# A change to a kernel

A Trainium2 kernel in raw Bass. Each change is traced through the code before it is run; then its result is given, and at the end why.

## The inputs

From the reference program:

~~~python
kernel_name = 'mk_dlrm_tower_d1_rec_r8_4526d2'
~~~

The reference program's inputs, by name, type and shape:

~~~text
dense_ctx: float32 [512, 16]
ids: int32 [512, 32]
tbl_0: float32 [1250, 32]
tbl_1: float32 [1250, 32]
tbl_2: float32 [1250, 32]
tbl_3: float32 [125000, 32]
tbl_4: float32 [12500, 32]
tbl_5: float32 [1250, 32]
tbl_6: float32 [1000, 32]
tbl_7: float32 [12500, 32]
tbl_8: float32 [1250, 32]
tbl_9: float32 [1000, 32]
tbl_10: float32 [1250, 32]
tbl_11: float32 [125000, 32]
tbl_12: float32 [125000, 32]
tbl_13: float32 [1250, 32]
tbl_14: float32 [1250, 32]
tbl_15: float32 [1000, 32]
tbl_16: float32 [125000, 32]
tbl_17: float32 [125000, 32]
tbl_18: float32 [1250, 32]
tbl_19: float32 [1000, 32]
tbl_20: float32 [1250, 32]
tbl_21: float32 [1000, 32]
tbl_22: float32 [1000, 32]
tbl_23: float32 [12500, 32]
tbl_24: float32 [125000, 32]
tbl_25: float32 [1250, 32]
tbl_26: float32 [12500, 32]
tbl_27: float32 [1250, 32]
tbl_28: float32 [125000, 32]
tbl_29: float32 [1000, 32]
tbl_30: float32 [1000, 32]
tbl_31: float32 [1250, 32]
W_top1: float32 [272, 512]
b_top1: float32 [512]
W_top2: float32 [512, 256]
b_top2: float32 [256]
W_top3: float32 [256, 1]
L0_rec_filter_0: float32 [1, 1024, 128]
L0_rec_filter_1: float32 [1, 4096, 128]
~~~

## The kernel

This version passes the check below. Parts that the changes do not touch are left out, as marked.

~~~python
import concourse.bass as bass
from concourse import mybir
from contextlib import ExitStack
P = 128
BATCH, FIELDS, COLS, FEATS = 512, 32, 32, 128
BT = BATCH // P
J = 4
UPT = COLS // J
UNITS = BT * UPT
W = J * P
REP = P // FIELDS
CHUNKS = (FIELDS // 2) // REP
LAST = CHUNKS
PARTS = [(0, 2), (2, CHUNKS), (LAST, LAST + 1)]
# ... lines 15 to 19 left out
PICK_STEPS = [(g, k) for g, (per, _) in enumerate(PICKS) for k in range(per)]
RING = 4
HB = 4
SPT = FIELDS // HB
STEPS = J * SPT
SUMS = 2
YB = 6
TR = 2 * J
OWNERS = ["SVSVSVSV", "SVSVSVSV"]
# ... lines 29 to 35 stand in the diff
AT_PART, AT_PART_F0 = 5, 6
AT_HI5, AT_LO5, AT_HI, AT_LO, AT_Z1 = 10, 12, 20, 22, 23
AT_TRANSPOSE, AT_EVACUATE, AT_COPY = 17, 17, 0
# ... lines 39 to 44 stand in the diff
MAC0, SCALED0, SUMS0, FINISHED0 = YB * HB, YB * SUMS, TR, 1
def steps_of(who, q):
    if q < 0:
        return -sum(OWNER[i % STEPS] == who for i in range(q + 1, 0))
    return sum(OWNER[i % STEPS] == who for i in range(q + 1))
MACS_PU = HB * steps_of("V", STEPS - 1)
SCALED_PU = SUMS * steps_of("S", STEPS - 1)
def tree(n):
    sizes = []
    while n > 2:
        sizes.append((n, n // 2))
# ... lines 56 to 59 left out
def bank_before(q):
    n = UPT * STEPS
    return q - YB if q >= YB else max(x for x in range(n - YB, n) if x % YB == q) - n
def tower(nc, ids, tables, w1a, w1b, w1s, f1, eye, dense_t, wt1, bt1, wt2, bt2, wt3, out):
# ... lines 64 to 67 left out
    with ctx:
        def sb(name, shape, dt=f32):
            return ctx.enter_context(nc.sbuf_tensor(name, shape, dt))
        def sem(name):
            return ctx.enter_context(nc.semaphore(name))
        ids_all = sb("ids_all", [P, BT, FIELDS], i32)
        rows_tiles = [sb(f"rows{t}", [P, FIELDS, COLS]) for t in range(2)]
        rows = rows_tiles[0]
        x_tiles = [sb(f"x{t}", [P, UPT, J, FIELDS]) for t in range(2)]
        ident = sb("ident", [P, P])
        xt = sb("xt", [P, P])
        xt_dram = nc.dram_tensor("xt_dram", (2 * FIELDS, J, P), f32, kind="Internal").ap()
# ... lines 80 to 86 left out
        zq_hi = sb("zq_hi", [P, W], f32r)
        zq_lo = sb("zq_lo", [P, W], f32r)
        f0q_hi = sb("f0q_hi", [P, FEATS], f32r)
        f0q_lo = sb("f0q_lo", [P, FEATS], f32r)
        f1_hi = sb("f1_hi", [P, FIELDS * FEATS], f32r)
        f1_lo = sb("f1_lo", [P, FIELDS * FEATS], f32r)
        cur_hi = sb("cur_hi", [P, 2, W], f32r)
        cur_lo = sb("cur_lo", [P, 2, W], f32r)
        scaled = sb("scaled", [P, TR, ROWS, FEATS])
        sums = sb("sums", [P, 2, J, FEATS])
        scratch = scaled[:, :, :, :].rearrange("p t r n -> p (t r n)")
        f1_raw = scratch[:, 0:FIELDS * FEATS]
        fa, fb = [scratch[:, (FIELDS + o * CHUNKS) * FEATS:(FIELDS + (o + 1) * CHUNKS) * FEATS]
# ... lines 100 to 102 left out
        x_twice = scratch[:, first:first + J * 2 * FIELDS].rearrange("p (j f) -> p j f", j=J)
        x_turned = (scratch[:, first + J * 2 * FIELDS:first + J * 2 * FIELDS + (CHUNKS + 2) * W]
# ... lines 105 to 109 left out
        for per, fields in PICKS:
            size = len(fields) * per * COLS
            small.append(scratch[0:PV, picks_at:picks_at + size])
            picks_at += size
        n_picked = len(PICKED_FIELDS)
        homes = [b_flat, scratch[:, picks_at:], z[:, :, :].rearrange("p c n -> p (c n)")]
        for (per, fields), home in zip(PICKS, homes):
            size = 3 * len(fields) * per * COLS
            pieces.append(home[0:PV, 0:size // 2].bitcast(bf16).rearrange("p (r s d) -> p r s d", s=3, d=COLS))
        one_hot = scratch[:, TR * ROWS * FEATS - RING * W // 2:].bitcast(bf16).rearrange("p (r n) -> p r n", r=RING)
        diag = f1_lo[:, 0:n_picked * P].rearrange("p (i b) -> p i b", b=P)
# ... lines 121 to 124 left out
        ones = sb("ones", [P, P], f32r)
        row_of = sb("row_of", [P, sum(sorted({per for per, _ in PICKS}))], i32)
        row_of_f = sb("row_of_f", [P, sum(sorted({per for per, _ in PICKS}))])
        z1 = sb("z1", [P, J, P])
# ... lines 129 to 148 stand in the diff
        y_flat = [y[:, :, :].rearrange("p h n -> p (h n)") for y in y_ps]
        order = [(UPT * STEPS - YB + k) % YB for k in range(YB)]
        h1_ps, h2_ps = [[y_flat[bank] for bank in banks]
                        for banks in (order[:MLP1 // P], order[MLP1 // P:])]
# ... lines 153 to 156 left out
        mlp_in = sem("mlp_in")
        dense_cleared = sem("dense_cleared")
        dense_in = sem("dense_in")
# ... lines 160 to 177 left out
        permuted = sem("permuted")
# ... lines 179 to 184 left out
        xt_ready = sem("xt_ready")
        xt_stored = sem("xt_stored")
        a_loaded = sem("a_loaded")
        b_loaded = [sem(f"b{part}_loaded") for part in range(NP)]
# ... lines 189 to 195 left out
        cur_done = sem("cur_done")
# ... lines 197 to 199 left out
        z1_reduced = sem("z1_reduced")
# ... lines 201 to 203 left out
        pool_chain = sem("pool_chain")
        sums_done = sem("sums_done")
        last_sum_done = sem("last_sum_done")
        finished = sem("finished")
# ... lines 208 to 214 stand in the diff
        row_ready = sem("row_ready")
        row_copied = sem("row_copied")
        out_stored = sem("out_stored")
        block = ctx.enter_context(nc.Block())
        def batch_tiles(engine, body):
            for t in range(BT):
                body(t, t == BT - 1)
        ids_ps = [y_flat[g] for g in range(len(PICKS))]
        picked_ps = [y_flat[len(PICKS) + g][:, 0:len(fields) * 3 * COLS].rearrange("p (i s d) -> p i s d", s=3, d=COLS)
                     for g, (_, fields) in enumerate(PICKS)]
        first_of = [sum(len(fields) for _, fields in PICKS[:g]) for g in range(len(PICKS))]
        steps_to = [sum(per for per, _ in PICKS[:g + 1]) for g in range(len(PICKS))]
        def turn(copy, c):
            j0 = x_twice[:, :, 0:FIELDS]
            offset, step = (0, 0) if c < 0 else (FIELDS // 2, 0) if c == LAST else (REP * c, 1)
            src = bass.AP(j0.tensor, j0.offset + offset, [list(j0.ap[0]), [2 * FIELDS, J], [step, REP], [1, FIELDS]])
            return copy(x_turned[:, c + 1, :, :].rearrange("p j (g f) -> p j g f", g=REP), src)
        @block.sync
        def _(sp):
            sp.dma_start(ids_all[:, :, :], ids.rearrange("(t p) f -> p t f", p=P)).then_inc(ids_in, 16)
            sp.dma_start(ident[:, :], eye).then_inc(eye_in, 16)
            for g, (per, fields) in enumerate(PICKS):
                for i, h in enumerate(fields):
                    rows_of = tables[h].rearrange("(p k) d -> p (k d)", k=per)
                    for a, b in ((0, PV_MAIN), (PV_MAIN, PV)):
                        sp.dma_start(small[g][a:b, i * per * COLS:(i + 1) * per * COLS],
                                     rows_of[a:b, :]).then_inc(small_in[g], 16)
            sp.dma_start(fa[:, :, :], w1a).then_inc(f0_in, 16)
            sp.dma_start(fb[:, :, :], w1b).then_inc(f0_in, 16)
            sp.dma_start(f0s[:, :], w1s).then_inc(f0_in, 16)
            sp.dma_start(f1_raw.rearrange("m (h n) -> m h n", n=FEATS),
                         f1.rearrange("(h m) n -> m h n", m=FEATS)).then_inc(f1_in, 16)
            def spread(unit, first=False):
                here, stored, copied, made, loads_done = [v if first else sp.to_reg(v) for v in (
                    unit, unit * 32, unit - 1, unit * NP, unit * (16 * REP) - 16 * REP)]
                if not first:
                    sp.wait_ge(a_loaded, loads_done)
                    for part in range(NP):
                        sp.wait_ge(b_loaded[part], loads_done)
                sp.wait_ge(xt_ready, here)
                for half in range(2):
                    dst = xt_dram[half * FIELDS:(half + 1) * FIELDS, :, :]
                    sp.dma_start(bass.AP(dst.tensor, dst.offset, [[P, J], [W, FIELDS], [1, P]]),
                                 xt[:, :]).then_inc(xt_stored, 16)
                sp.wait_ge(xt_stored, stored)
                if not first:
                    sp.wait_ge(a_copied, copied)
                for g in range(REP):
                    src = xt_dram[0:FIELDS, :, :]
                    sp.dma_start(a_rows[g * FIELDS:(g + 1) * FIELDS, :],
                                 bass.AP(src.tensor, src.offset, [[W, FIELDS], [1, W]])).then_inc(a_loaded, 16)
                if not first:
                    sp.wait_ge(products, made)
                for part, (lo_c, hi_c) in enumerate(PARTS):
                    for g in range(REP):
                        group = slice(g * FIELDS, (g + 1) * FIELDS)
                        from_row = FIELDS // 2 if lo_c == LAST else REP * lo_c + g
                        src = xt_dram[from_row:from_row + FIELDS, :, :]
                        src = bass.AP(src.tensor, src.offset, [[W, FIELDS], [REP * W, hi_c - lo_c], [1, W]])
                        sp.dma_start(b_rows[group, lo_c:hi_c, :], src).then_inc(b_loaded[part], 16)
            spread(1, first=True)
            sp.wait_ge(dense_cleared, 2)
            for g in range(REP):
# ... lines 278 to 291 stand in the diff
        def _(pool):
            def gather(h, t):
                pool.indirect_dma_start(
                    out=rows_tiles[t % 2][:, h, :], out_offset=None, in_=tables[h],
                    in_offset=bass.IndirectOffsetOnAxis(ap=ids_all[:, t, h:h + 1], axis=0)).then_inc(gathered, 16)
            at = 0
            for per in sorted({per for per, _ in PICKS}):
                nc.gpsimd.iota(row_of[:, at:at + per], [[1, per]], base=0, channel_multiplier=per).then_inc(rows_counted, 1)
                at += per
# ... lines 301 to 309 left out
            def lower_part(unit):
                pool.wait_ge(zq_hi_done, unit)
                nc.gpsimd.tensor_tensor(zq_lo[:, :], z[:, 0, :], zq_hi[:, :].bitcast(f32),
                                        ALU.subtract).then_inc(zq_lo_done, 1)
            def add_up(unit, u, pair, tiles=2):
                last_step = (u * J + 2 * pair + tiles) * SPT - 1
                pool.wait_ge(scaled_done, (unit - u) * SCALED_PU + (SCALED0 + SUMS * steps_of("S", last_step)))
                pool.wait_ge(macs, (unit - u) * MACS_PU + (MAC0 + HB * steps_of("V", last_step)))
                first = (u % 2) * J + 2 * pair
                t = scaled[:, first:first + tiles, :, :]
                level = sum(len(x) for x in TREES[:pair])
                for n, half in TREES[pair]:
                    nc.gpsimd.tensor_tensor(t[:, :, 0:half, :], t[:, :, 0:half, :], t[:, :, n - half:n, :],
                                            ALU.add).then_inc(pool_chain, 1)
                    level += 1
                    if pair == 1 and n == TREES[1][0][0] and unit + 2 < UNITS:
                        lower_part(unit + 2)
                    pool.wait_ge(pool_chain, unit * LEVELS_PU + level)
                if pair == 0:
                    pool.wait_ge(finished, unit + 1)
                nc.gpsimd.tensor_tensor(sums[:, u % 2, 2 * pair:2 * pair + tiles, :], t[:, :, 0, :], t[:, :, 1, :],
                                        ALU.add).then_inc(sums_done, tiles)
            lower_part(1)
            def body(t, last):
                per_unit = GATHERS_FIRST if t == 0 else GATHERS
                h = GATHERS_AHEAD if t == 0 else sum(sum(n) for n in GATHERS[EARLY:])
                for u in range(UPT):
                    unit = t * UPT + u
                    if u == EARLY:
                        h = 0
# ... lines 340 to 345 stand in the diff
                                gather(h, to)
                                h += 1
            batch_tiles(pool, body)
        @block.tensor
        def _(pe):
            def transpose(unit, dg, need):
                pe.wait_ge(permuted, need)
                pe.wait_ge(products, unit * NP)
                pe.wait_ge(hi5_done, unit)
                pe.wait_ge(lo5_done, unit)
                nc.tensor.transpose(a_ps[:, 0:P], x_tiles[unit // UPT % 2][:, dg, :, :], ident[:, :]).then_inc(transposed, 1)
            def layer1(unit, c, first=False):
# ... lines 358 to 361 left out
                if c == 0 and not first:
                    pe.wait_ge(f0q_lo_done, 1)
                    pe.wait_ge(zq_hi_done, unit)
                    nc.tensor.matmul(cur_ps[:, :], f0q_hi[:, :], zq_hi[:, :], start=False, stop=False)
                    nc.tensor.matmul(cur_ps[:, :], f0q_lo[:, :], zq_hi[:, :], start=False, stop=False)
                    pe.wait_ge(zq_lo_done, unit)
                    nc.tensor.matmul(cur_ps[:, :], f0q_hi[:, :], zq_lo[:, :], start=False, stop=False)
                elif c < LAST:
                    part = [lo_c <= c < hi_c for lo_c, hi_c in PARTS].index(True)
                    pe.wait_ge(products, unit * NP + part + 1)
                    nc.tensor.matmul(cur_ps[:, :], f0[:, c, :], z[:, c, :],
                                     start=(c == (0 if first else 1)), stop=False)
                else:
                    pe.wait_ge(lo5_done, unit + 1)
                    nc.tensor.matmul(cur_ps[:, :], f0p[:, :], zp[:, :], start=False, stop=True).then_inc(cur_done, 1)
# ... lines 377 to 379 left out
            for g, (per, fields) in enumerate(PICKS):
# ... lines 381 to 383 left out
            for n, (g, k) in enumerate(PICK_STEPS):
# ... lines 385 to 388 left out
                for i in range(len(fields)):
                    last = nc.tensor.matmul(picked_ps[g][:, i, :, :].rearrange("p s d -> p (s d)"),
# ... lines 391 to 394 left out
                last.then_inc(picked, 1)
            pe.wait_ge(eye_in, 16)
            pe.wait_ge(joined, len(PICKS))
            for c in range(-1, CHUNKS + 1):
                by_act = c < CHUNKS - 1
                pe.wait_ge(turned[0] if by_act else turned[1], c + 2 if by_act else c - (CHUNKS - 2))
                dst = a_ps if c < 0 else y_flat[c]
                for j in range(J):
                    last = nc.tensor.transpose(dst[:, j * P:(j + 1) * P], x_turned[:, c + 1, j, :], ident[:, :])
                last.then_inc(first_transposed, 1)
                if c < 0:
                    pe.wait_ge(permuted, 1)
                    nc.tensor.transpose(y_flat[YB - 1][:, 0:P], x_tiles[0][:, 1, :, :], ident[:, :]).then_inc(first_transposed, 1)
# ... lines 408 to 411 left out
            pe.wait_ge(xt_ready, 1)
            pe.wait_ge(f1_split, 1)
            def body(t, last):
                for u in range(UPT):
                    unit = t * UPT + u
                    look, look2 = not (last and u == UPT - 1), not (last and u >= UPT - 2)
                    for q in range(STEPS):
                        j, c = q // SPT, q % SPT
# ... lines 420 to 425 stand in the diff
                            transpose(unit + 2, dg, 2 * ((unit + 2) // UPT) + (3 if first_part else 4))
                        if q == 0:
                            pe.wait_ge(hi_done, unit + 1)
                            pe.wait_ge(lo_done, unit + 1)
# ... lines 430 to 432 left out
                        if OWNER[before % STEPS] == "V":
                            pe.wait_ge(macs, t * (UPT * MACS_PU) + (MAC0 + HB * steps_of("V", before)))
                        else:
                            pe.wait_ge(scaled_done, t * (UPT * SCALED_PU) + (SCALED0 + SUMS * steps_of("S", before)))
                        bank = y_flat[step % YB]
                        cols = slice(c * W, (c + 1) * W)
                        hi = cur_hi[:, u % 2, j * P:(j + 1) * P]
                        lo = cur_lo[:, u % 2, j * P:(j + 1) * P]
                        nc.tensor.matmul(bank, hi, f1_hi[:, cols], start=True, stop=False)
# ... lines 442 to 490 stand in the diff
                act.wait_ge(transposed, unit - 1)
                act.wait_ge(xt_stored, unit * 32 - 32)
                nc.scalar.copy(xt[:, :], a_ps[:, 0:P]).then_inc(xt_ready, 1)
            def copy_a(unit):
                act.wait_ge(a_loaded, unit * (16 * REP))
                nc.scalar.copy(a_ps[:, :], a_rows[:, :]).then_inc(a_copied, 1)
            def upper_part(unit):
                act.wait_ge(products, unit * NP + 1)
                act.wait_ge(cur_done, unit)
                nc.scalar.copy(zq_hi[:, :], z[:, 0, :]).then_inc(zq_hi_done, 1)
            def hi5(unit):
                act.wait_ge(products, unit * NP + NP)
                nc.scalar.copy(zp[:, :], a_ps[:, :]).then_inc(hi5_done, 1)
            def hi(unit, parity):
                act.wait_ge(cur_done, unit + 1)
                nc.scalar.activation(cur_hi[:, parity, :], cur_ps[:, :], ACT.Relu).then_inc(hi_done, 1)
            def permute(a, b, t=0):
                nc.scalar.copy(x_tiles[t % 2][:, a:b, :, :].rearrange("p g j h -> p (g j) h"),
                               rows_tiles[t % 2][:, :, a * J:b * J].rearrange("p h d -> p d h")).then_inc(permuted, 1)
            def copy_low(g):
                act.wait_ge(picked, steps_to[g])
# ... lines 512 to 518 stand in the diff
            act.sem_inc(scaled_done, SCALED0)
            act.wait_ge(rows_counted, len({per for per, _ in PICKS}))
            nc.scalar.copy(row_of_f[:, :], row_of[:, :]).then_inc(picks_ready, 1)
            act.wait_ge(ids_in, 16)
            nc.scalar.copy(ids_f[:, :], ids_all[:, 0, :]).then_inc(picks_ready, 1)
            act.wait_ge(eye_in, 16)
            act.wait_ge(picks_ready, 2)
            for i in range(n_picked // 2):
                h = PICKED_FIELDS[i]
                nc.scalar.mul(diag[:, i, :], ident[:, :], ids_f[:, h:h + 1]).then_inc(diag_done[0], 1)
            for g in range(len(PICKS)):
# ... lines 530 to 532 left out
                for s, src in enumerate((upper, bytes_[:, :, :, 1], bytes_[:, :, :, 0])):
                    nc.scalar.copy(pieces[g][:, :, s, :], src).then_inc(cut, 1)
# ... lines 535 to 537 left out
            nc.scalar.copy(f1_hi[:, :], f1_raw).then_inc(f1_hi_done, 1)
# ... lines 539 to 541 left out
            for half in range(2):
                nc.scalar.copy(x_twice[:, :, half * FIELDS:(half + 1) * FIELDS],
                               rows[:, :, 0:J].rearrange("p h d -> p d h")).then_inc(doubled, 1)
            act.wait_ge(doubled, 2)
            for c in range(-1, CHUNKS - 1):
                if c == 0:
                    permute(1, 2)
                turn(nc.scalar.copy, c).then_inc(turned[0], 1)
                if c == 0:
                    act.wait_ge(first_transposed, 1)
                    nc.scalar.copy(a_first[:, :], a_ps[:, :]).then_inc(first_a, 1)
                    act.wait_ge(first_transposed, 2)
                    nc.scalar.copy(xt[:, :], y_flat[YB - 1][:, 0:P]).then_inc(xt_ready, 1)
# ... lines 555 to 558 left out
            def body(t, last):
                for u in range(UPT):
                    unit = t * UPT + u
                    look, look2 = not (last and u == UPT - 1), not (last and u >= UPT - 2)
                    for q in range(STEPS):
                        j, c = q // SPT, q % SPT
                        step = u * STEPS + q
                        if u == EARLY and not last and q in AT_PERMUTE:
                            half = AT_PERMUTE.index(q)
                            act.wait_ge(gathered, (t + 1) * (16 * FIELDS) + 16 * len(FIRST_GATHERS))
                            act.wait_ge(macs, t * UPT * MACS_PU + MAC0)
                            act.wait_ge(scaled_done, t * UPT * SCALED_PU + SCALED0)
                            permute(half * UPT // 2, (half + 1) * UPT // 2, t + 1)
                        if unit == 0 and q == AT_PERMUTE[0]:
                            permute(EARLY, UPT)
                        if look and q == AT_COPY:
                            copy_a(unit + 1)
                        if look2 and q == AT_EVACUATE:
                            evacuate(unit + 2)
                        if look and q == AT_PART:
# ... lines 579 to 585 stand in the diff
                        if OWNER[q] != "S":
                            continue
                        if c == 0:
                            act.wait_ge(sums_done, unit * J + (j + 1))
                        act.wait_ge(y_ready, t * (UPT * STEPS) + (step + 1))
                        row = HB * OWNER[j * SPT:q].count("S")
                        for r in range(HB):
                            h = c * HB + r
                            mul = nc.scalar.mul(scaled[:, (u % 2) * J + j, row + r, :],
                                                y_ps[step % YB][:, r, :], x_tiles[t % 2][:, u, j, h:h + 1])
# ... lines 596 to 613 stand in the diff
                n = 16 * REP
                lo_c, hi_c = PARTS[part]
                dve.wait_ge(b_loaded[part], unit * n)
                dve.wait_ge(a_copied, unit)
                if lo_c == LAST:
                    nc.vector.tensor_tensor(a_ps[:, :], a_ps[:, :], b_rows[:, LAST, :], ALU.mult).then_inc(products, 1)
                else:
                    a = a_ps[:, :]
# ... lines 622 to 624 left out
            def first_product(c):
                dve.wait_ge(first_a, 1)
                dve.wait_ge(first_transposed, c + 3)
                dst = a_ps[:, :] if c == LAST else z[:, c, :]
                made = nc.vector.tensor_tensor(dst, y_flat[c], a_first[:, :], ALU.mult)
                if any(c == hi_c - 1 for _, hi_c in PARTS):
                    made.then_inc(products, 1)
            def lo5(unit):
                half = slice(P // 2, P)
                dve.wait_ge(hi5_done, unit + 1)
                nc.vector.tensor_tensor(zp[half, :], a_ps[half, :], zp[half, :].bitcast(f32),
                                        ALU.subtract).then_inc(lo5_done, 1)
            def lo(unit, parity):
                dve.wait_ge(hi_done, unit + 1)
                nc.vector.scalar_tensor_tensor(cur_lo[:, parity, :], cur_ps[:, :], 0.0,
                                               cur_hi[:, parity, :].bitcast(f32), ALU.max,
                                               ALU.subtract).then_inc(lo_done, 1)
            def rest_of_dense(n):
                p_, raw, start, width = ((dense_p, dense_raw, 2 * FIELDS, 2 * FIELDS),
                                         (wt1_dp, wt1_d_raw, FIELDS, FIELDS),
                                         (wt1_dp, wt1_d_raw, 3 * FIELDS, FIELDS))[n]
                dve.wait_ge(dense_parted, 2)
                part = slice(start, start + width)
                nc.vector.tensor_tensor(p_[part, :], raw[part, :], p_[part, :].bitcast(f32),
                                        ALU.subtract).then_inc(dense_parted, 1)
            def add_z1(unit, u, t):
                flat = z1[:, :, :].rearrange("p j b -> p (j b)")
                if u == 0:
                    nc.vector.tensor_scalar(flat, cur_ps[:, :], 0.0, None, ALU.max).then_inc(z1_added, 1)
                else:
                    dve.wait_ge(z1_added, unit)
                    nc.vector.scalar_tensor_tensor(flat, cur_ps[:, :], 0.0, flat, ALU.max, ALU.add).then_inc(z1_added, 1)
                if u == UPT - 1:
                    dve.wait_ge(z1_added, unit + 1)
                    nc.vector.tensor_reduce(z1_all[:, bass.ts(t, P)], z1[:, :, :].rearrange("p j b -> p b j"),
                                            AX.X, ALU.add).then_inc(z1_reduced, 1)
            def finish(unit, parity, u, final=False):
# ... lines 662 to 666 left out
                else:
                    dve.wait_ge(finished, (unit + 1) + FINISHED0)
                    nc.vector.scalar_tensor_tensor(z2[:, :, :], sums[:, parity, :, :], 0.0, z2[:, :, :],
                                                   ALU.max, ALU.add).then_inc(finished, 1)
            def reduce_z2(unit, slot):
# ... lines 672 to 678 stand in the diff
            dve.wait_ge(eye_in, 16)
            nc.vector.tensor_scalar(ones[:, :], ident[:, :], 0.0, 1.0, ALU.mult, ALU.add).then_inc(ones_done, 1)
            dve.wait_ge(picks_ready, 2)
            for i in range(n_picked // 2, n_picked):
                h = PICKED_FIELDS[i]
                nc.vector.tensor_scalar(diag[:, i, :], ident[:, :], ids_f[:, h:h + 1], None,
                                        ALU.mult).then_inc(diag_done[1], 1)
            def join(g):
                mine = slice(first_of[g], first_of[g] + len(PICKS[g][1]))
                dve.wait_ge(low_copied, g + 1)
                nc.vector.scalar_tensor_tensor(low_word[:, mine, :], picked_ps[g][:, :, 1, :], 256.0, low[:, mine, :],
                                               ALU.mult, ALU.add).then_inc(low_joined, 1)
                dve.wait_ge(low_joined, g + 1)
                for i, h in enumerate(PICKS[g][1]):
                    done = nc.vector.tensor_tensor(rows[:, h, :].bitcast(i32), picked_ps[g][:, i, 0, :].bitcast(i32),
                                                   low_word[:, first_of[g] + i, :], ALU.bitwise_or)
                done.then_inc(joined, 1)
            widths = sorted({per for per, _ in PICKS})
            for n, (g, k) in enumerate(PICK_STEPS):
                per, fields = PICKS[g]
                size = len(fields) * P
                row = sum(w for w in widths if w < per) + k
# ... lines 701 to 703 left out
                nc.vector.tensor_scalar(one_hot[0:PV, n % RING, 0:size], ids_ps[g][0:PV, 0:size],
                                        row_of_f[0:PV, row:row + 1], None, ALU.is_equal).then_inc(one_hot_done, 1)
                if (g, k) == (1, PICKS[1][0] - 1):
                    dve.wait_ge(f0_in, 48)
                    nc.vector.tensor_tensor(f0[:, :, :], fa[:, :, :], fb[:, :, :], ALU.add).then_inc(f0_folded, 1)
# ... lines 709 to 712 left out
                    for r in (1, 3):
                        part = slice(r * FIELDS, (r + 1) * FIELDS)
                        nc.vector.tensor_tensor(f0p[part, :], f0s[part, :], f0p[part, :].bitcast(f32),
                                                ALU.subtract).then_inc(f0_parted, 1)
# ... lines 717 to 719 left out
            def rest_of_f1(half):
                cols = slice(half * FIELDS * FEATS // 2, (half + 1) * FIELDS * FEATS // 2)
                nc.vector.tensor_tensor(f1_lo[:, cols], f1_raw[:, cols], f1_hi[:, cols].bitcast(f32),
                                        ALU.subtract).then_inc(f1_split, 1)
# ... lines 724 to 732 left out
            def body(t, last):
                for u in range(UPT):
                    unit = t * UPT + u
                    look = not (last and u == UPT - 1)
                    for q in range(STEPS):
                        j, c = q // SPT, q % SPT
                        step = u * STEPS + q
                        if q == AT_FINISH:
                            finish(unit - 1, (u + 1) % 2, (u - 1) % UPT)
                            if u == 0:
                                reduce_z2(unit - 1, t)
                        if look and q in AT_PRODUCT:
                            product(unit + 1, AT_PRODUCT.index(q))
# ... lines 746 to 749 left out
                            nc.vector.tensor_copy(f0q_hi[:, :], f0[:, 0, :]).then_inc(f0q_hi_done, 1)
                        if unit == 0 and q == AT_PART_F0 + 4:
                            dve.wait_ge(f0q_hi_done, 1)
                            nc.vector.tensor_tensor(f0q_lo[:, :], f0[:, 0, :], f0q_hi[:, :].bitcast(f32),
# ... lines 754 to 759 stand in the diff
                            add_z1(unit + 1, (u + 1) % UPT, t)
                        if OWNER[q] != "V":
                            continue
                        start = "V" not in OWNER[j * SPT:q]
                        if start:
                            dve.wait_ge(scaled_done, t * (UPT * SCALED_PU)
                                        + (SCALED0 + SUMS * steps_of("S", u * STEPS + j * SPT - 1) + 1))
                        dve.wait_ge(y_ready, t * (UPT * STEPS) + (step + 1))
                        for r in range(HB):
                            h = c * HB + r
                            a = scaled[:, (u % 2) * J + j, r % SUMS, :]
                            if not (start and r < SUMS):
                                dve.wait_ge(macs, t * (UPT * MACS_PU)
                                            + (MAC0 + HB * steps_of("V", step - 1) + r - SUMS + 1))
                            nc.vector.scalar_tensor_tensor(a, y_ps[step % YB][:, r, :], x_tiles[t % 2][:, u, j, h:h + 1], a,
                                                           ALU.mult, ALU.add).then_inc(macs, 1)
            batch_tiles(dve, body)
            dve.wait_ge(scaled_done, SCALED0 + UNITS * SCALED_PU)
            dve.wait_ge(macs, MAC0 + UNITS * MACS_PU)
            last_rows = scaled[:, TR - 1, :, :].rearrange("p r n -> p n r")
            nc.vector.tensor_reduce(sums[:, (UNITS - 1) % 2, J - 1, :], last_rows, AX.X,
# ... lines 781 to 786 stand in the diff
    from concourse import mybir as _mybir
    from concourse.bass_utils import run_bass_kernel_spmd as _run
    nc = _bacc.Bacc("TRN2", target_bir_lowering=False, num_devices=1)
    arrays = {}
# ... lines 791 to 795 left out
    s = REP * _np.arange(CHUNKS)[None, :, None] + _np.arange(REP)[:, None, None]
# ... lines 797 to 799 left out
    pair_s = _np.tile(i * FIELDS + (i + FIELDS // 2) % FIELDS, REP)
    filter_0 = _np.asarray(inputs["L0_rec_filter_0"])[0]
    args = [
# ... lines 803 to 810 left out
        put("wt1", inputs["W_top1"]),
        put("bt1", _np.asarray(inputs["b_top1"]).reshape(MLP1 // P, P).T),
        put("wt2", inputs["W_top2"]),
        put("bt2", _np.asarray(inputs["b_top2"]).reshape(MLP2 // P, P).T),
        put("wt3", _np.asarray(inputs["W_top3"]).reshape(MLP2 // P, P).T),
    ]
    out = nc.dram_tensor("out", (BATCH, 1), _mybir.dt.float32, kind="ExternalOutput").ap()
# ... lines 818 to 820 left out
~~~

## The check

Each version is built for the chip and then run in the instruction-level simulator with its race detector on. The run must end, and the outputs must be finite and agree with the reference within bounds. A version can fail by a data race, a semaphore race, a deadlock, NaN or inf, wrong values, a read of memory that it has not written, or a refusal by the build. The simulator fills memory that was never written with NaN and refuses most reads of bytes that still belong to an earlier tile.

## Change 1, to the kernel above

~~~diff
--- before.py
+++ after.py
@@ -29,7 +29,7 @@
 OWNER = "".join(OWNERS[j // 2] for j in range(J))
 ROWS = max(o.count("S") for o in OWNERS) * HB
 MLP1, MLP2, DENSE = 512, 256, 16
-Z2_PARTS = [(0, BT - 1), (BT - 1, BT)]
+AHEAD = (BT - 1) * P
 AT_PERMUTE = [5, 12]
 AT_PRODUCT = [2, 5, 8]
 AT_LAYER1 = {9: 1, 11: 2, 13: 3, 16: 0, 18: LAST}
@@ -39,6 +39,9 @@
 AT_FINISH = 30
 AT_DENSE, AT_DENSE_REST = 24, 27
 EARLY = UPT - 2
+WEIGHTS_FROM = (BT - 1) * UPT
+AT_WT2, AT_WT1 = (UNITS - 3, (4, 14)), (UNITS - 2, (24, 28))
+AT_Z1_HI, AT_Z1_LO, AT_Z2T, AT_Z2T_HI, AT_Z2T_LO = 4, 8, 6, 12, 16
 GATHERS = [(2, 4), (2, 2), (2, 2), (2, 2), (2, 2), (2, 0), (2, 2), (2, 2)]
 GATHERS_AHEAD = 10
 GATHERS_FIRST = [(2, 2), (2, 2), (2, 2), (2, 2), (2, 2), (2, 0), (2, 2), (2, 2)]
@@ -129,20 +132,28 @@
         z2 = sb("z2", [P, J, FEATS])
         z1_all = sb("z1_all", [P, BT * P])
         z2_all = sb("z2_all", [P, BT + 1, FEATS])
-        z2_t = sb("z2_t", [P, BATCH])
+        z2_t = sb("z2_t", [P, P])
         dense_raw = sb("dense_raw", [P, BATCH])[:, :]
         wt1_d_raw = sb("wt1_d_raw", [P, MLP1])[:, :]
         dense_p = sb("dense_p", [P, BATCH], f32r)
         wt1_dp = sb("wt1_dp", [P, MLP1], f32r)
-        wt1_sb = sb("wt1_sb", [P, 2, MLP1])
-        wt2_sb = sb("wt2_sb", [P, MLP1 // P, MLP2])
+        wt2_hi = sb("wt2_hi", [P, MLP1 // P, MLP2], f32r)
+        wt2_lo = sb("wt2_lo", [P, MLP1 // P, MLP2], f32r)
+        wt1_hi = sb("wt1_hi", [P, 2, MLP1], f32r)
+        wt1_lo = [sb(f"wt1_lo{k}", [P, MLP1], f32r) for k in range(2)]
+        wt1_raw = rows_tiles[0][:, :, :].rearrange("p (k h) d -> p k (h d)", k=2)
+        wt2_raw = rows_tiles[1][:, :, :].rearrange("p (k h) d -> p k (h d)", k=MLP1 // P)
+        z1_hi, z1_lo = cur_hi[:, 0, :], cur_lo[:, 0, :]
+        z2t_hi, z2t_lo = [part[:, 0:AHEAD] for part in (zq_hi, zq_lo)]
         wt3_sb = sb("wt3_sb", [P, MLP2 // P])
-        bt1_sb = sb("bt1_sb", [P, MLP1 // P])
         bt2_sb = sb("bt2_sb", [P, MLP2 // P])
-        h1_size, h2_size = MLP1 // P * BATCH, MLP2 // P * BATCH
-        h1 = scratch[:, 0:h1_size].rearrange("p (k b) -> p k b", b=BATCH)
-        h2 = scratch[:, h1_size:h1_size + h2_size].rearrange("p (k b) -> p k b", b=BATCH)
-        y_row = scratch[0:1, h1_size + h2_size:h1_size + h2_size + BATCH]
+        h1_hi, h1_lo = [part[:, 0:MLP1 // P * AHEAD].rearrange("p (k b) -> p k b", b=AHEAD) for part in (f1_hi, f1_lo)]
+        at, late = 0, []
+        for blocks, width in ((MLP1 // P, P), (MLP1 // P, P), (MLP1 // P, P), (MLP2 // P, AHEAD), (MLP2 // P, P)):
+            late.append(scratch[:, at:at + blocks * width].rearrange("p (k b) -> p k b", b=width))
+            at += blocks * width
+        h1_part, h1_sum, h1_last, h2_ahead, h2_last = late
+        y_row = scratch[0:1, at:at + BATCH]
         y_ps = [ctx.enter_context(nc.psum_tensor(f"y_ps{i}", [P, HB, FEATS], f32)) for i in range(YB)]
         cur_ps = ctx.enter_context(nc.psum_tensor("cur_ps", [P, W], f32))
         a_ps = ctx.enter_context(nc.psum_tensor("a_ps", [P, W], f32))
@@ -208,7 +219,21 @@
         z2_reduced = sem("z2_reduced")
         z2t_ready = sem("z2t_ready")
         z2t_copied = sem("z2t_copied")
+        z2t_hi_done = sem("z2t_hi_done")
+        z2t_lo_done = sem("z2t_lo_done")
+        z1_hi_done = sem("z1_hi_done")
+        z1_lo_done = sem("z1_lo_done")
+        wt_in = sem("wt_in")
+        wt1_hi_done = sem("wt1_hi_done")
+        wt1_lo_done = sem("wt1_lo_done")
+        wt2_hi_done = sem("wt2_hi_done")
+        wt2_lo_done = sem("wt2_lo_done")
         h1_ready = sem("h1_ready")
+        h1_hi_done = sem("h1_hi_done")
+        h1_lo_done = sem("h1_lo_done")
+        h1_last_ready = sem("h1_last_ready")
+        h1_part_done = sem("h1_part_done")
+        h1_added = sem("h1_added")
         h1_done = sem("h1_done")
         h2_ready = sem("h2_ready")
         h2_done = sem("h2_done")
@@ -278,14 +303,20 @@
                 part = slice(g * FIELDS, g * FIELDS + DENSE)
                 sp.dma_start(dense_raw[part, :], dense_t).then_inc(dense_in, 16)
                 sp.dma_start(wt1_d_raw[part, :], wt1[2 * P:2 * P + DENSE, :]).then_inc(dense_in, 16)
-            sp.dma_start(wt1_sb[:, :, :], wt1[0:2 * P, :].rearrange("(k p) n -> p k n", p=P)).then_inc(mlp_in, 16)
-            sp.dma_start(wt2_sb[:, :, :], wt2.rearrange("(k p) n -> p k n", p=P)).then_inc(mlp_in, 16)
             sp.dma_start(wt3_sb[:, :], wt3).then_inc(mlp_in, 16)
-            sp.dma_start(bt1_sb[:, :], bt1).then_inc(mlp_in, 16)
             sp.dma_start(bt2_sb[:, :], bt2).then_inc(mlp_in, 16)
-            with sp.Fori(2, UNITS) as unit:
+            with sp.Fori(2, WEIGHTS_FROM) as unit:
                 spread(unit)
-            sp.wait_ge(row_copied, 1)
+            sp.wait_ge(permuted, 2 * BT + 2)
+            for g in range(2):
+                row = g * FIELDS + DENSE
+                sp.dma_start(wt1_d_raw[row:row + 1, :], bt1.rearrange("p (o m) -> o m p", o=1),
+                             allow_slow_non_contiguous=True).then_inc(dense_in, 16)
+            sp.dma_start(wt1_raw, wt1[0:2 * P, :].rearrange("(k p) n -> p k n", p=P)).then_inc(wt_in, 16)
+            sp.dma_start(wt2_raw, wt2.rearrange("(k p) n -> p k n", p=P)).then_inc(wt_in, 16)
+            with sp.Fori(WEIGHTS_FROM, UNITS) as unit:
+                spread(unit)
+            sp.wait_ge(row_copied, 2)
             sp.dma_start(out.rearrange("b o -> o b"), y_row).then_inc(out_stored, 16)
             sp.wait_ge(out_stored, 16)
         @block.gpsimd
@@ -340,6 +371,16 @@
                     to = t + 2 if u >= EARLY else t + 1
                     for pair in range(2):
                         add_up(unit, u, pair, tiles=1 if last and u == UPT - 1 and pair == 1 else 2)
+                        if last and pair == 1 and unit == AT_WT2[0]:
+                            pool.wait_ge(wt2_hi_done, 2)
+                            nc.gpsimd.tensor_tensor(wt2_lo[:, :, :], wt2_raw, wt2_hi[:, :, :].bitcast(f32),
+                                                    ALU.subtract).then_inc(wt2_lo_done, 1)
+                        if last and pair == 1 and unit == AT_WT1[0]:
+                            pool.wait_ge(wt1_hi_done, 2)
+                            pool.wait_ge(cur_done, UNITS)
+                            for k in range(2):
+                                nc.gpsimd.tensor_tensor(wt1_lo[k][:, :], wt1_raw[:, k, :], wt1_hi[:, k, :].bitcast(f32),
+                                                        ALU.subtract).then_inc(wt1_lo_done, 1)
                         if to < BT:
                             for _ in range(per_unit[u][pair]):
                                 pool.wait_ge(permuted, 2 * to + 2 if to > 1 else 3)
@@ -420,6 +461,11 @@
                         step = u * STEPS + q
                         if look and q in AT_LAYER1:
                             layer1(unit + 1, AT_LAYER1[q])
+                        if unit == UNITS - 1 and q == AT_Z2T:
+                            pe.wait_ge(z2_reduced, BT)
+                            for i in range(BT - 1):
+                                last_z2t = nc.tensor.transpose(a_ps[:, i * P:(i + 1) * P], z2_all[:, i + 1, :], ident[:, :])
+                            last_z2t.then_inc(z2t_ready, 1)
                         if look2 and q == AT_TRANSPOSE:
                             dg = (u + 2) % UPT
                             first_part = dg < (EARLY if unit + 2 < UPT else UPT // 2)
@@ -442,49 +488,58 @@
                         nc.tensor.matmul(bank, hi, f1_lo[:, cols], start=False, stop=False)
                         nc.tensor.matmul(bank, lo, f1_hi[:, cols], start=False, stop=True).then_inc(y_ready, 1)
             batch_tiles(pe, body)
-            pe.wait_ge(mlp_in, 16 * 5)
             pe.wait_ge(dense_parted, 5)
-            pe.wait_ge(z1_reduced, BT)
-            pe.wait_ge(xt_ready, UNITS - 1)
-            def transpose_z2(part):
-                lo_t, hi_t = Z2_PARTS[part]
-                pe.wait_ge(z2_reduced, hi_t + 1)
-                if part > 0:
-                    pe.wait_ge(z2t_copied, part)
-                for t in range(lo_t, hi_t):
-                    last = nc.tensor.transpose(a_ps[:, t * P:(t + 1) * P], z2_all[:, t + 1, :], ident[:, :])
-                last.then_inc(z2t_ready, 1)
-            transpose_z2(0)
+            pe.wait_ge(z1_lo_done, 1)
+            pe.wait_ge(wt1_lo_done, 2)
+            pe.wait_ge(z2t_lo_done, 1)
+            ahead, rest = slice(0, AHEAD), slice(AHEAD, BATCH)
             for m in range(MLP1 // P):
                 cols = slice(m * P, (m + 1) * P)
                 pe.wait_ge(macs, (BT - 1) * UPT * MACS_PU + MAC0 + HB * steps_of("V", UPT * STEPS - YB + m))
                 pe.wait_ge(scaled_done, (BT - 1) * UPT * SCALED_PU + SCALED0
                            + SUMS * steps_of("S", UPT * STEPS - YB + m))
-                nc.tensor.matmul(h1_ps[m], wt1_sb[:, 0, cols], z1_all[:, :], start=True, stop=False)
+                nc.tensor.matmul(h1_ps[m], wt1_hi[:, 0, cols], z1_hi, start=True, stop=False)
+                nc.tensor.matmul(h1_ps[m], wt1_lo[0][:, cols], z1_hi, start=False, stop=False)
+                nc.tensor.matmul(h1_ps[m], wt1_hi[:, 0, cols], z1_lo, start=False, stop=False)
                 nc.tensor.matmul(h1_ps[m], wt1_dp[:, cols], dense_p[:, :], start=False, stop=False)
-            for part, (lo_t, hi_t) in enumerate(Z2_PARTS):
-                b = slice(lo_t * P, hi_t * P)
-                if part > 0:
-                    transpose_z2(part)
-                pe.wait_ge(z2t_copied, part + 1)
-                for m in range(MLP1 // P):
-                    last = nc.tensor.matmul(h1_ps[m][:, b], wt1_sb[:, 1, m * P:(m + 1) * P], z2_t[:, b],
-                                            start=False, stop=(part == 1))
-                    if part == 1:
-                        last.then_inc(h1_ready, 1)
+                nc.tensor.matmul(h1_ps[m][:, ahead], wt1_hi[:, 1, cols], z2t_hi, start=False, stop=False)
+                nc.tensor.matmul(h1_ps[m][:, ahead], wt1_lo[1][:, cols], z2t_hi, start=False, stop=False)
+                nc.tensor.matmul(h1_ps[m][:, ahead], wt1_hi[:, 1, cols], z2t_lo, start=False, stop=True).then_inc(h1_ready, 1)
             pe.wait_ge(macs, MAC0 + UNITS * MACS_PU)
             pe.wait_ge(scaled_done, SCALED0 + UNITS * SCALED_PU)
+            pe.wait_ge(wt2_lo_done, 1)
+            for m in range(MLP2 // P):
+                cols = slice(m * P, (m + 1) * P)
+                for k in range(MLP1 // P):
+                    pe.wait_ge(h1_hi_done, k + 1)
+                    nc.tensor.matmul(h2_ps[m][:, ahead], wt2_hi[:, k, cols], h1_hi[:, k, :], start=(k == 0), stop=False)
+                    nc.tensor.matmul(h2_ps[m][:, ahead], wt2_lo[:, k, cols], h1_hi[:, k, :], start=False, stop=False)
+                if m == 0:
+                    pe.wait_ge(z2_reduced, BT + 1)
+                    nc.tensor.transpose(a_ps[:, rest], z2_all[:, BT, :], ident[:, :]).then_inc(z2t_ready, 1)
+            pe.wait_ge(z2t_copied, 1)
+            for m in range(MLP1 // P):
+                done = nc.tensor.matmul(a_ps[:, m * P:(m + 1) * P], wt1_raw[:, 1, m * P:(m + 1) * P], z2_t[:, :],
+                                        start=(m == 0), stop=(m == MLP1 // P - 1))
+            done.then_inc(h1_last_ready, 1)
+            for m in range(MLP2 // P):
+                for k in range(MLP1 // P):
+                    pe.wait_ge(h1_lo_done, k + 1)
+                    done = nc.tensor.matmul(h2_ps[m][:, ahead], wt2_hi[:, k, m * P:(m + 1) * P], h1_lo[:, k, :],
+                                            start=False, stop=(k == MLP1 // P - 1))
+                done.then_inc(h2_ready, 1)
             for m in range(MLP2 // P):
                 for k in range(MLP1 // P):
                     pe.wait_ge(h1_done, k + 1)
-                    last = nc.tensor.matmul(h2_ps[m], wt2_sb[:, k, m * P:(m + 1) * P], h1[:, k, :],
+                    done = nc.tensor.matmul(h1_ps[m][:, 0:P], wt2_raw[:, k, m * P:(m + 1) * P], h1_last[:, k, :],
                                             start=(k == 0), stop=(k == MLP1 // P - 1))
-                last.then_inc(h2_ready, 1)
-            for k in range(MLP2 // P):
-                pe.wait_ge(h2_done, k + 1)
-                last = nc.tensor.matmul(cur_ps[0:1, :], wt3_sb[:, k:k + 1], h2[:, k, :],
-                                        start=(k == 0), stop=(k == MLP2 // P - 1))
-            last.then_inc(row_ready, 1)
+                done.then_inc(h2_ready, 1)
+            pe.wait_ge(mlp_in, 16 * 2)
+            for part, (dst, h2) in enumerate(((cur_ps[0:1, ahead], h2_ahead), (a_ps[0:1, 0:P], h2_last))):
+                for k in range(MLP2 // P):
+                    pe.wait_ge(h2_done, part * (MLP2 // P) + k + 1)
+                    done = nc.tensor.matmul(dst, wt3_sb[:, k:k + 1], h2[:, k, :], start=(k == 0), stop=(k == MLP2 // P - 1))
+                done.then_inc(row_ready, 1)
         @block.scalar
         def _(act):
             def evacuate(unit):
@@ -512,7 +567,7 @@
                 nc.scalar.copy(low[:, first_of[g]:first_of[g] + len(PICKS[g][1]), :],
                                picked_ps[g][:, :, 2, :]).then_inc(low_copied, 1)
             def part_dense():
-                act.wait_ge(dense_in, 16 * 2 * REP)
+                act.wait_ge(dense_in, 16 * 2 * REP + 16 * 2)
                 nc.scalar.copy(dense_p[:, :], dense_raw).then_inc(dense_parted, 1)
                 nc.scalar.copy(wt1_dp[:, :], wt1_d_raw).then_inc(dense_parted, 1)
             act.preload_act_table(ACT.Relu)
@@ -579,7 +634,21 @@
                             upper_part(unit + 1)
                         if look and q == AT_HI5:
                             hi5(unit + 1)
-                        if unit == 1 and q == AT_DENSE:
+                        if unit == AT_WT2[0] and q in AT_WT2[1]:
+                            blocks = slice(2 * AT_WT2[1].index(q), 2 * AT_WT2[1].index(q) + 2)
+                            act.wait_ge(wt_in, 16 * 2)
+                            nc.scalar.copy(wt2_hi[:, blocks, :], wt2_raw[:, blocks, :]).then_inc(wt2_hi_done, 1)
+                        if unit == AT_WT1[0] and q in AT_WT1[1]:
+                            k = AT_WT1[1].index(q)
+                            act.wait_ge(wt_in, 16 * 2)
+                            nc.scalar.copy(wt1_hi[:, k, :], wt1_raw[:, k, :]).then_inc(wt1_hi_done, 1)
+                        if unit == UNITS - 1 and q == AT_Z1_HI:
+                            act.wait_ge(z1_reduced, BT)
+                            nc.scalar.copy(z1_hi, z1_all[:, :]).then_inc(z1_hi_done, 1)
+                        if unit == UNITS - 1 and q == AT_Z2T_HI:
+                            act.wait_ge(z2t_ready, 1)
+                            nc.scalar.copy(z2t_hi, a_ps[:, 0:AHEAD]).then_inc(z2t_hi_done, 1)
+                        if unit == WEIGHTS_FROM + 1 and q == AT_DENSE:
                             part_dense()
                         if look and q == AT_HI:
                             hi(unit + 1, (u + 1) % 2)
@@ -596,18 +665,27 @@
                             if (r + 1) % (HB // SUMS) == 0:
                                 mul.then_inc(scaled_done, 1)
             batch_tiles(act, body)
-            for part, (lo_t, hi_t) in enumerate(Z2_PARTS):
-                b = slice(lo_t * P, hi_t * P)
-                act.wait_ge(z2t_ready, part + 1)
-                nc.scalar.copy(z2_t[:, b], a_ps[:, b]).then_inc(z2t_copied, 1)
+            ahead, rest = slice(0, AHEAD), slice(AHEAD, BATCH)
             for m in range(MLP1 // P):
                 act.wait_ge(h1_ready, m + 1)
-                nc.scalar.activation(h1[:, m, :], h1_ps[m], ACT.Relu, bias=bt1_sb[:, m:m + 1]).then_inc(h1_done, 1)
+                nc.scalar.activation(h1_hi[:, m, :], h1_ps[m][:, ahead], ACT.Relu).then_inc(h1_hi_done, 1)
+                nc.scalar.copy(h1_part[:, m, :], h1_ps[m][:, rest]).then_inc(h1_part_done, 1)
+            act.wait_ge(z2t_ready, 2)
+            nc.scalar.copy(z2_t[:, :], a_ps[:, rest]).then_inc(z2t_copied, 1)
+            for m in range(MLP1 // P):
+                act.wait_ge(h1_added, m + 1)
+                nc.scalar.activation(h1_last[:, m, :], h1_sum[:, m, :], ACT.Relu).then_inc(h1_done, 1)
+            act.wait_ge(mlp_in, 16 * 2)
             for m in range(MLP2 // P):
                 act.wait_ge(h2_ready, m + 1)
-                nc.scalar.activation(h2[:, m, :], h2_ps[m], ACT.Relu, bias=bt2_sb[:, m:m + 1]).then_inc(h2_done, 1)
+                nc.scalar.activation(h2_ahead[:, m, :], h2_ps[m][:, ahead], ACT.Relu, bias=bt2_sb[:, m:m + 1]).then_inc(h2_done, 1)
+            for m in range(MLP2 // P):
+                act.wait_ge(h2_ready, MLP2 // P + m + 1)
+                nc.scalar.activation(h2_last[:, m, :], h1_ps[m][:, 0:P], ACT.Relu, bias=bt2_sb[:, m:m + 1]).then_inc(h2_done, 1)
             act.wait_ge(row_ready, 1)
-            nc.scalar.copy(y_row, cur_ps[0:1, :]).then_inc(row_copied, 1)
+            nc.scalar.copy(y_row[:, ahead], cur_ps[0:1, ahead]).then_inc(row_copied, 1)
+            act.wait_ge(row_ready, 2)
+            nc.scalar.copy(y_row[:, rest], a_ps[0:1, 0:P]).then_inc(row_copied, 1)
         @block.vector
         def _(dve):
             def product(unit, part):
@@ -672,7 +750,7 @@
                 dve.wait_ge(finished, (unit + 1) + (FINISHED0 + 1))
                 nc.vector.tensor_reduce(z2_all[:, slot, :], z2[:, :, :].rearrange("p j n -> p n j"),
                                         AX.X, ALU.add).then_inc(z2_reduced, 1)
-            nc.vector.memset(dense_raw, 0.0).then_inc(dense_cleared, 1)
+            nc.vector.memset(dense_raw, 1.0).then_inc(dense_cleared, 1)
             nc.vector.memset(wt1_d_raw, 0.0).then_inc(dense_cleared, 1)
             dve.sem_inc(macs, MAC0)
             nc.vector.memset(z2[:, :, :], 0.0).then_inc(finished, FINISHED0)
@@ -754,6 +832,13 @@
                                                     ALU.subtract).then_inc(f0q_lo_done, 1)
                         if last and u in (2, 3, 4) and q == AT_DENSE_REST:
                             rest_of_dense(u - 2)
+                        if unit == UNITS - 1 and q == AT_Z1_LO:
+                            dve.wait_ge(z1_hi_done, 1)
+                            nc.vector.tensor_tensor(z1_lo, z1_all[:, :], z1_hi.bitcast(f32), ALU.subtract).then_inc(z1_lo_done, 1)
+                        if unit == UNITS - 1 and q == AT_Z2T_LO:
+                            dve.wait_ge(z2t_hi_done, 1)
+                            nc.vector.tensor_tensor(z2t_lo, a_ps[:, 0:AHEAD], z2t_hi.bitcast(f32),
+                                                    ALU.subtract).then_inc(z2t_lo_done, 1)
                         if look and q == AT_LO:
                             lo(unit + 1, (u + 1) % 2)
                         if look and q == AT_Z1:
@@ -781,6 +866,16 @@
                                     ALU.add).then_inc(last_sum_done, 1)
             finish(UNITS - 1, (UNITS - 1) % 2, UPT - 1, final=True)
             reduce_z2(UNITS - 1, BT)
+            for m in range(MLP1 // P):
+                dve.wait_ge(h1_hi_done, m + 1)
+                dve.wait_ge(h1_part_done, m + 1)
+                nc.vector.scalar_tensor_tensor(h1_lo[:, m, :], h1_ps[m][:, 0:AHEAD], 0.0, h1_hi[:, m, :].bitcast(f32),
+                                               ALU.max, ALU.subtract).then_inc(h1_lo_done, 1)
+            dve.wait_ge(h1_last_ready, 1)
+            for m in range(MLP1 // P):
+                dve.wait_ge(h1_part_done, m + 1)
+                nc.vector.tensor_tensor(h1_sum[:, m, :], a_ps[:, m * P:(m + 1) * P], h1_part[:, m, :],
+                                        ALU.add).then_inc(h1_added, 1)
 def kernel(**inputs):
     import numpy as _np
     import concourse.bacc as _bacc
~~~

### Trace

1. Hunks in order.
 - Constants: `AHEAD` = 384 and `WEIGHTS_FROM` = 24. `AT_WT2` is unit 29, q 4/14; `AT_WT1` is unit 30, q 24/28. In unit 31: z1 hi q4, z1 lo q8, z2 transposes q6, z2 hi q12, z2 lo q16.
 - Buffers: `z2_t` shrinks to 128 columns. `wt1_sb`, `wt2_sb` and `bt1_sb` go; hi/lo tiles arrive. Raw weights sit in `rows_tiles`, `z1_hi/lo` in `cur_hi/lo[:,0]`, `z2t_hi/lo` in `zq_hi/lo`, `h1_hi/lo` in `f1_hi/lo`, the rest in `scratch`.
 - Semaphores: new ones for each stage.
 - SP: the loop is split at 24; `bt1` goes to rows 16 and 48 of `wt1_d_raw`; raw weights are loaded.
 - Pool: `wt2_lo`, `wt1_lo`.
 - PE: transposes inside unit 31; new tail.
 - ACT: weight copies, z1/z2 hi, later `part_dense`, new tail.
 - DVE: memset 1.0, z1/z2 lo, new tail.

2. Space. Removed: 4096+4096+16+1536 = 9744 B. Added: four 4096 B groups = 16384 B. Growth is 6640 B per partition. The declared tiles, with natural sizes for the unseen ones, come to about 191 KiB against roughly 208 KiB usable. That leaves well over 5 KiB, though lines 80-86 are left out.

3. Shapes. `rows_tiles[0]` is 32x32 = 1024 elements, viewed [2,512]; `rows_tiles[1]` is viewed [4,256]. Both match wt1's first 256 rows and wt2. `h1_hi` takes 4*384 = 1536 of 4096. The `late` offsets are 0, 512, 1024, 1536, 2304, then `y_row` at 2560..3072.

4. Are the row tiles free when the weights land? The PE waits use 3/4 for tile 0 and 5/6 for tile 1, so tile 0 makes 4 permutes and later tiles two each; 4+2+2+2 = 10 = `2 * BT + 2`. Permutes 9 and 10 read `rows_tiles[1]` at unit 22, q 5 and 12, after their gathers. No gather follows, by `if to < BT`. `sp.wait_ge(permuted, 2 * BT + 2)` closes it.

5. Does that SP wait stall the loop it sits in? Spreads 2..23 are issued first. ACT's unit 22 q 0 needs `a_loaded` for unit 23, already issued; the permute waits need gathers and work up to the end of tile 1. Nothing before q 12 of unit 22 needs spread(24), whose `xt_ready` arrives only at q 17. No cycle.

6. Bias folding. `dense_raw` is 1.0 except data rows, so rows 16-31 of each group are ones; `wt1_d_raw` is zero there except rows 16 and 48. After splitting, `dense_p` rows 64-127 hold raw minus hi, which is 0 for the ones. `wt1_dp` row 16 is bias hi and row 48 bias lo, so the product adds the bias once. "p (o m) -> o m p" gives element m*128+p, the order `put("bt1", ...)` had transposed. The memset precedes through `dense_cleared`. Increments are 8*16 + 2*16 = 160, exactly the wait in `part_dense`. It now runs in unit 25, before `rest_of_dense` in units 26-28. The destination is [1,512] and the source [1,4,128], equal in count; `sp.dma_start(bass.AP(...), xt[:, :])` already pairs unequal ranks.

7. Weight splitting. ACT waits `wt_in` 32, both loads; Pool waits two hi copies, then subtracts with SBUF operands only, as GpSimd must. The Pool block in unit 29 comes after that unit's sums, so ACT in unit 31 (needing 125-8 = 117, unit 29's first) is not starved. `cur_done` 32 comes from `layer1(31, LAST)` in unit 30 q 18, which needs nothing from Pool beyond `lower_part(31)`, issued inside `add_up(29)`. It terminates.

8. z1 halves over `cur_hi[:,0]`. Unit 30 is parity 0, unit 31 parity 1. Is PE finished with unit 30 when ACT writes at unit 31 q 4? ACT has waited `y_ready` for q 0 and q 2 of unit 31, and the Trainium skill's TensorE page says matmuls complete in program order. `z1_reduced` 4 comes from unit 30 q 23. DVE writes `cur_lo[:,0]` after `z1_hi_done`. Ordered.

9. z2 transposes in `a_ps` at q 6. `z2_reduced` 4 is reached at unit 24 q 30, when slots 1..3 hold tiles 0..2. The removed `xt_ready` wait: the last other user of `a_ps` is `lo5(31)`, and PE's `layer1(31, LAST)` waited `lo5_done` 32; `evacuate(31)` and `copy_a(31)` lie upstream through SP's loads and the products. ACT reads after `z2t_ready` 1, DVE after `z2t_hi_done`, so that bank never has two users. `zq_hi` was last read by PE in unit 30 and by `lower_part(31)`, which PE joined through `zq_lo_done`.

10. Scratch reuse, the sharpest question: `h1_part` overwrites `scaled` tile 0, and `add_up(30)` used tiles 0-3 on Pool. ACT's `sums_done` reaches only unit 29. The other path is PE's `pe.wait_ge(wt1_lo_done, 2)`. Both increments come from Pool instructions issued after `add_up(30)` pair 1; each Q7 core runs its shares in order and completion needs all eight, so `add_up(30)` is finished. PE's `h1_ready` passes that on to ACT. This closes the reuse.

11. h1 in PSUM. The banks are order 4,5,0,1, waited through steps 250..253; h2 takes 2,3 after the full waits. The last z2 matmuls write only the first 384 columns; the remaining 128 hold z1, dense and bias. Could reading them mid-group be refused? The removed code read columns whose own last matmul had stop=False. `f1_hi/lo` are overwritten only after `h1_ready`, hence after unit 31's matmuls.

12. Tail matmuls. `start=(m == 0)` into `a_ps` clears the whole bank's bits; blocks 1..3 use disjoint columns and overwrite. The transpose's data in 384:512 has been copied by then, by `z2t_copied`. h2's lo terms accumulate with start=False on banks 2,3, where nothing has started since. The last tile's h2 reuses banks 4,5: `h1_done` follows `h1_added`, which DVE issues after all `h1_lo` reads. `a_ps[0:1]` is rewritten only after `h2_done` 3, beyond all four `h1_added`.

13. Tail cycle check. DVE finishes z2 before touching h1, so PE's `z2_reduced` 5 arrives. PE emits `h1_last_ready` before waiting `h1_lo_done`; DVE does `h1_lo` before waiting `h1_last_ready`. ACT does `z2_t` before waiting `h1_added`. No loop. `mlp_in` totals 32, as waited; SP waits `row_copied` 2.

14. Numerics. Hi/lo products omit only lo*lo; the last tile uses full fp32. Rest columns receive z2 through `h1_sum` before ReLU, bias included.

15. Weighing. No fault followed from the printed lines. The riskiest access is ACT's `h1_part` over `scaled` tile 0, closed by `pe.wait_ge(wt1_lo_done, 2)`. Residual doubt lies in the strided bias DMA and left-out lines. The forecast is a pass.

Verdict before the run: it passes the check (chance of passing: 83 in 100).

### Result

The version passed the check. It also gave the right result on a Trainium2 chip.

## Why change 1 passed

A near version failed with a data race:

~~~text
PsumBankConflict: PSUM bank conflict (core 0): DVE READ(y_ps4) and the earlier Activation READ(y_ps4) both use PSUM bank 4, partitions 0-31, and nothing orders them: the earlier instruction is Activation instruction #2253 and engine DVE is only synchronized with Activation instructions through #2252.
Prior Instruction I-9627 : ACT TensorCopy out=[dt.float32@scaled_set:[[16384, 128], [1, 128]]] in=[dt.float32@y_ps4_set+384:[[512, 128], [1, 128]]]  update:S[h1_part_done]++1
[cut]
~~~

From that version to this one:

~~~diff
--- before.py
+++ after.py
@@ -869,4 +869,5 @@
             for m in range(MLP1 // P):
                 dve.wait_ge(h1_hi_done, m + 1)
+                dve.wait_ge(h1_part_done, m + 1)
                 nc.vector.scalar_tensor_tensor(h1_lo[:, m, :], h1_ps[m][:, 0:AHEAD], 0.0, h1_hi[:, m, :].bitcast(f32),
                                                ALU.max, ALU.subtract).then_inc(h1_lo_done, 1)
~~~

The riskiest spot is the tail's PSUM bank that two engines read. For each `m`, Activation reads `h1_ps[m]` twice: the Relu into `h1_hi`, then the copy of the last 128 columns into `h1_part`. DVE reads the first 384 columns of the same bank for `h1_lo`. `h1_hi_done` covers only the first Activation read. `dve.wait_ge(h1_part_done, m + 1)` holds DVE until the second is complete.

The near version lacks that line. Its message names DVE READ(y_ps4) against Activation READ(y_ps4) in bank 4, partitions 0-31. The prior instruction I-9627 reads from offset 384 and increments `h1_part_done`, so it is the `m = 0` copy. DVE was synchronized through #2252, likely the Relu, but not #2253. Bank 4 is `h1_ps[0]`, since 250 % 6 = 4.

The deciding rule comes from the message and from the Trainium skill's PSUM page: two engines on one bank and quadrant collide even when both only read and their columns are disjoint. The page reports such read pairs raising the error on trn2; no chip run of the near version is shown.

The added wait makes no cycle: Activation's copy needs only `h1_ready`.

The trace in hindsight. The forecast was right. One clause is false: step 14 says that the last tile uses full fp32, but that holds for its z2 product, from `wt1_raw` and `z2_t`, and for its second layer, from `wt2_raw` and `h1_last`, and not for its z1 product. Its z1 product uses the hi/lo halves, since `z1_hi` and `z1_lo` span all 512 columns of `h1_ps[m]`. The result did not depend on it. Step 10's closing of the `scaled` reuse through `wt1_lo_done`, and step 13's cycle check, carried most of the verdict and hold on recount. The trace missed the Activation/DVE read pair on the h1 banks: step 11 asked only whether a mid-group read is legal, and step 12 looked only at later writes to those banks. `h1_part_done` is never quoted as the guard, though step 9 checked the same kind of pair for `a_ps`. Step 2's total of about 191 KiB rested partly on left-out lines, as did step 4's permute count. The pass settles the doubts about space and the strided bias DMA; the chip run gave the right result too.

To carry over. When a change makes two engines read one PSUM bank, check that the second engine waits for every earlier read of that bank by the first, including reads of other columns, and not only for the read whose result it uses.
